# A change to a kernel

A Trainium2 kernel in Tile for eight cores. Each change is traced through the code before it is run; then its result is given, and at the end why.

## The inputs

From the reference program:

~~~python
kernel_name = 'mk_macaron_d1_jaxref_r8_ae5849'
~~~

The reference program's inputs, by name, type and shape, before any split over the cores:

~~~text
L0_attn_x: bfloat16 [1, 2048, 128]
L0_attn_Wqkv: bfloat16 [128, 384]
L0_attn_Wproj: bfloat16 [128, 128]
L0_ffn_Wqkv: bfloat16 [6, 128, 3072]
L0_ffn_q_scale: bfloat16 [6, 64]
L0_ffn_k_scale: bfloat16 [6, 64]
L0_ffn_Wo: bfloat16 [6, 1024, 128]
L0_ffn_ln_g: bfloat16 [6, 128]
L0_ffn_ln_b: bfloat16 [6, 128]
L0_ffn_W1: bfloat16 [6, 128, 682]
L0_ffn_b1: bfloat16 [6, 682]
L0_ffn_W2: bfloat16 [6, 341, 128]
L0_ffn_b2: bfloat16 [6, 128]
~~~

## The kernel

This version passes the check below. Parts that the changes do not touch are left out, as marked.

~~~python
import numpy as np
import ml_dtypes
import concourse.bass as bass
import concourse.tile as tile
from concourse import mybir
F32 = mybir.dt.float32
BF = mybir.dt.bfloat16
OP = mybir.AluOpType
AF = mybir.ActivationFunctionType
AX = mybir.AxisListType.X
DEPTH = 6
HALF = 341
NEG = -30000.0
SAFE = float(np.exp(40.0))
SHARD = ("core_a", "core_b", "hbm")
def input_shard_spec():
    return {
        "L0_attn_x": (None, SHARD, None),
        "L0_ffn_Wo": (None, SHARD, None),
    }
def _constants():
    p = np.arange(128)
# ... lines 23 to 30 left out
        for hf in range(2):
# ... lines 32 to 40 left out
    kk = p % 64
    mt = np.where((kk[:, None] >= i[None]) & (kk[:, None] <= i[None] + 32), 0.0, NEG)
    masks["maskt"] = mt
    ls = np.zeros((128, 32))
    ls[:64, :] = 1
    ls[:64, 1] = 0
    ls[64:, 1] = 1
    c["sums"] = ls
    sub = np.zeros((128, 4, 128))
    for j in range(4):
# ... lines 51 to 63 left out
    for r in range(8):
        tt = 256 * r + np.arange(256)
        fr = tt[None, :] * inv_freq[:, None]
        z = base[:, None] ** ((tt[None, :] - 1024) / 16.0)
        four = np.stack([np.cos(fr) * z, np.sin(fr) * z, np.cos(fr) / z, np.sin(fr) / z], 1)
        percore[r, :, :1024] = np.tile(four.reshape(32, 1024), (4, 1))
        full = np.zeros((128, 512))
        for g in range(2):
            for ch in range(2):
                for_s = masks["masks"].copy()
                for_t = masks["maskt"].copy()
                if r == 0 and ch == 0:
                    for_s[:32, :32] = NEG
                full[:, (2 * g + ch) * 64 : (2 * g + ch) * 64 + 64] = for_s
                for t2 in range(2):
                    m = for_t.copy()
                    if r == 0 and ch == 0 and t2 == 0:
                        m[:32] = NEG
                    o = 256 + 128 * t2 + (2 * g + ch) * 32
# ... lines 83 to 85 left out
    y = np.arange(3968) - 1920
    caus = np.where(y[None, :] <= p[:, None], 0.0, NEG)
    xx = np.arange(3968) - 1920
    caust = np.where(p[:, None] <= xx[None, :], 0.0, NEG)
    return const, offs, percore, caus.astype(ml_dtypes.bfloat16), caust.astype(ml_dtypes.bfloat16)
def kernel(tc, ins, outs):
# ... lines 92 to 102 left out
    with contextlib.ExitStack() as es:
        ec = es.enter_context
        cst = ec(tc.sbuf_pool(name="cst", bufs=1))
        fes = contextlib.ExitStack()
        def open_pools(n):
            return (
                fes.enter_context(tc.sbuf_pool(name=f"wk{n}", bufs=2)),
                fes.enter_context(tc.sbuf_pool(name=f"wkk{n}", bufs=4)),
                fes.enter_context(tc.psum_pool(name=f"ps{n}", bufs=4)),
                fes.enter_context(tc.psum_pool(name=f"pss{n}", bufs=2)),
            )
        wk, wk3, ps, ps2 = open_pools(0)
        ET = mybir.EngineType
        ENG = {ET.PE, ET.Activation, ET.DVE, ET.Pool}
        fes.enter_context(tc.manual_schedule(engines=ENG))
        V, S, G, T = nc.vector, nc.scalar, nc.gpsimd, nc.tensor
        def load_x():
            x0n = wk.tile([128, 2, 128], BF, name="x0n", tag="io", bufs=3)
            nc.sync.dma_start(out=x0n[:], in_=x_in.rearrange("o (t p) c -> p (o t) c", p=128))
            return x0n
        x0n = load_x()
        const = cst.tile(list(const_np.shape), BF, name="const")
        nc.sync.dma_start(out=const[:], in_=d_const[:, :])
        def C(name, n=None):
            a, b = offs[name]
            v = const[:, a:b]
            return v if n is None else v.rearrange("p (n m) -> p n m", n=n)
        core = cst.tile([128, 1536], BF, name="core")
        nc.sync.dma_start(out=core[:], in_=d_core[bass.ds(pid * 128, 128), :])
# ... lines 132 to 134 left out
        qrow = cst.tile([12, 64], BF, name="qrow")
        nc.scalar.dma_start(out=qrow[0:6, :], in_=ins["L0_ffn_q_scale"][:, :])
        nc.scalar.dma_start(out=qrow[6:12, :], in_=ins["L0_ffn_k_scale"][:, :])
        lnrow = cst.tile([12, 128], BF, name="lnrow")
        nc.scalar.dma_start(out=lnrow[0:6, :], in_=ins["L0_ffn_ln_g"][:, :])
        nc.scalar.dma_start(out=lnrow[6:12, :], in_=ins["L0_ffn_ln_b"][:, :])
        b2row = cst.tile([DEPTH, 128], BF, name="b2row")
        nc.scalar.dma_start(out=b2row[:], in_=ins["L0_ffn_b2"][:, :])
        b1r = cst.tile([DEPTH, 2, 342], BF, name="b1r")
        nc.gpsimd.memset(b1r[:], 0.0)
        nc.scalar.dma_start(out=b1r[:, :, 0:HALF], in_=ins["L0_ffn_b1"].rearrange("l (n h) -> l n h", n=2))
        wvwo = wk.tile([128, 2176], BF, name="wvwo", tag="wqkraw", bufs=2)
# ... lines 147 to 151 left out
        for l in range(DEPTH):
            a = wk.tile([128, 2176], BF, name="wqkraw", bufs=2)
            nc.sync.dma_start(out=a[:, 0:2048], in_=Wqkv[l, :, 0:2048])
            wqkraw.append(a)
            wqk.append(cst.tile([128, 2, 4, 2, 4, 32], BF, name=f"wqk{l}"))
            b = cst.tile([128, 2, 342], BF, name=f"w1p{l}")
# ... lines 158 to 160 left out
            d = cst.tile([114, 3, 128], BF, name=f"w2_{l}")
# ... lines 162 to 164 left out
        wattn = cst.tile([128, 384], BF, name="wattn")
        nc.sync.dma_start(out=wattn[:], in_=ins["L0_attn_Wqkv"][:, :])
        wproj = cst.tile([128, 128], BF, name="wproj")
        nc.sync.dma_start(out=wproj[:], in_=ins["L0_attn_Wproj"][:, :])
        eps = cst.tile([128, 1], F32, name="eps")
        G.memset(eps[:], 1e-5)
        tiny = cst.tile([128, 1], F32, name="tiny")
        G.memset(tiny[:], 1e-30)
        ones_bf = C("ones")
        NL = 2 * DEPTH
        rx = [cst.tile([128, 9, 34], BF, name=f"rx{i}") for i in range(DEPTH)] * 2
        rk = [cst.tile([128, 9, 2, 128], BF, name=f"rk{i}") for i in range(DEPTH)] * 2
        rf = [cst.tile([128, 9, 2], BF, name=f"rf{i}") for i in range(DEPTH)] * 2
# ... lines 178 to 181 left out
        wvo = cst.tile([128, 8, DEPTH, 2, 128], BF, name="wvo")
        xg = cst.tile([128, 8, 256], BF, name="xg")
        xgn = cst.tile([128, 8, 2, 128], BF, name="xgn")
        og = cst.tile([128, 8, 2, 128], BF, name="og")
        xs1 = [cst.tile([128, 290], BF, name=f"xs1_{i}") for i in range(2)]
        xs2 = [cst.tile([128, 258], BF, name=f"xs2_{i}") for i in range(2)]
# ... lines 188 to 192 left out
        flg = cst.tile([128, 8], BF, name="flg")
        shared.append(flg)
        def open_collective():
            cc = fes.enter_context(tc.collective(replica_groups=[list(range(8))], shared_outs=[t[:] for t in shared], sems=nsem))
            return cc, iter(cc.sems)
        cc, sem_iter = open_collective()
        good = cst.tile([128, 1], mybir.dt.int32, name="good")
        okay = cst.tile([128, 256], BF, name="okay")
        G.memset(okay[:], 1.0)
        def bcast(dst_ap, dst_tile, src, pat="R p f -> S p R f"):
            sem = next(sem_iter)
            cc.remote_dma_broadcast_einops(dst_ap, src, remote_sem=sem, repeat=pat)
            cc.wait_inc(sem, 16, acquire=[dst_tile[:]])
        tabs = [cst.tile([128, 8, 256], BF, name=f"tab{l}") for l in range(DEPTH)]
        lnc = cst.tile([128, 12], F32, name="lnc")
        lnbm = cst.tile([128, DEPTH, DEPTH], BF, name="lnbm")
        qsc = cst.tile([128, 2, 12], F32, name="qsc")
        x_stack = [cst.tile([128, 128], F32, name=f"xst{c}") for c in range(2)]
        x_res = [cst.tile([128, 128], F32, name=f"xrs{c}") for c in range(2)]
        gq = cst.tile([128, 128], BF, name="gq")
        wvp = cst.tile([128, 128], BF, name="wvp")
        def run(fast):
            x0 = x0n if fast else load_x()
            def prep_values():
                wvt = wk3.tile([128, DEPTH, 128], BF, name="wvt", tag="ysb")
                for q in range(2):
                    tp = ps.tile([128, 512], BF, name="tp", tag="sm")
# ... lines 220 to 222 left out
                for q in range(2):
                    pv = ps2.tile([128, 2, 512], F32, name="pv", tag="ss")
                    mine = wk3.tile([128, 3, 2, 128], BF, name="mine", tag="ysb")
# ... lines 226 to 231 left out
            def prep_small():
                tq = ps.tile([128, 512], BF, name="tq", tag="sm")
                T.transpose(tq[0:64, 0:12], qrow[:], ident[0:12, 0:12])
                T.transpose(tq[:, 16:28], lnrow[:], ident[0:12, 0:12])
                qst = cst.tile([64, 12], BF, name="qst")
# ... lines 237 to 241 left out
                qrep = ps.tile([128, 512], F32, name="qrep", tag="sm")
                sel4 = cst.tile([64, 2, 4, 32], BF, name="sel4")
# ... lines 244 to 250 left out
            def prep_weights(l):
                e = V if l == 0 else G
                raw = wqkraw[l][:, 0:2048].rearrange("c (q g r p f) -> c q g r p f", q=2, g=4, r=4, p=2)
                for qk in range(2):
                    for p_ in range(2):
                        e.tensor_copy(wqk[l][:, qk, :, p_, :, :], raw[:, qk, :, :, p_, :])
            def prep_layer(l):
                e = V if l == 0 else G
                t = tabs[l]
                for qk in range(2):
                    for p_ in range(2):
                        sc = qsc[:, p_, 6 * qk + l : 6 * qk + l + 1]
                        for j in range(2):
                            f = (8.0 if qk == 0 else 1.0) * (-1.0 if j == 1 and p_ == 1 else 1.0)
                            e.tensor_scalar(t[:, 4 * j + 2 * qk + p_, :], btab[:, 2 * qk + j, :], sc, f, OP.mult, OP.mult)
            def prep_bias():
                bp = ps2.tile([128, 2, 512], F32, name="bp", tag="ss")
                for l in range(DEPTH):
                    for n in range(2):
                        T.matmul(bp[0:DEPTH, n, 0:342], lhsT=lnbm[:, l, :], rhs=w1p[l][:, n, :], start=(l == 0), stop=(l == DEPTH - 1))
                V.tensor_tensor(b1r[:], bp[0:DEPTH, :, 0:342], b1r[:], OP.add)
            def prep_mid():
                wt = ps.tile([128, 512], BF, name="wt", tag="sm")
                for j in range(3):
                    T.transpose(wt[:, 128 * j : 128 * j + 128], wattn[:, 128 * j : 128 * j + 128], ident)
                wts = cst.tile([128, 384], BF, name="wts")
                V.tensor_copy(wts[:], wt[:, 0:384])
                gp = ps.tile([128, 512], F32, name="gp", tag="sm")
                T.matmul(gp[:, 0:128], lhsT=wts[:, 0:128], rhs=wts[:, 128:256], start=True, stop=True)
                T.matmul(gp[:, 128:256], lhsT=wts[:, 256:384], rhs=wproj[:], start=True, stop=True)
                V.tensor_scalar(gq[:], gp[:, 0:128], 128.0**-0.5, None, OP.mult)
                V.tensor_copy(wvp[:], gp[:, 128:256])
            def onehot(l):
                return ident[0:DEPTH, l : l + 1].broadcast_to([DEPTH, 128])
            def warm(dst):
                T.matmul(dst, lhsT=ident, rhs=mask, start=True, stop=True, skip_group_check=True)
            def layernorm(src_bf, dst, n=128, gain=None):
                xc = ps.tile([128, 512], F32, name="xc", tag="sm")
                T.matmul(xc[:, 0:n], lhsT=C("center"), rhs=src_bf, start=True, stop=True)
                sq = wk.tile([128, 128], BF, name="lnsq")
                S.activation(sq[:, 0:n], xc[:, 0:n], AF.Square)
                T.matmul(xc[:, 256 : 256 + n], lhsT=C("mean"), rhs=sq[:, 0:n], start=True, stop=True)
                lnv = wk.tile([128, 128], F32, name="lnv")
                S.activation(lnv[:, 0:n], xc[:, 256 : 256 + n], AF.Ln, bias=eps[:, 0:1])
                rstd = wk.tile([128, 128], F32, name="rstd")
                S.activation(rstd[:, 0:n], lnv[:, 0:n], AF.Exp, scale=-0.5)
                if gain is None:
                    V.tensor_tensor(dst, xc[:, 0:n], rstd[:, 0:n], OP.mult)
                else:
                    V.scalar_tensor_tensor(dst, xc[:, 0:n], gain, rstd[:, 0:n], OP.mult, OP.mult)
            def write_shift(dst, x, off, c):
                o = off + 128 * c
                V.tensor_copy(dst[0:64, o : o + 128], x[0:64, :])
                S.activation(dst[64:128, o + 1 : o + 129], x[64:128, :], AF.Copy)
            S.preload_act_table_set("natural_log_exp_and_others")
            def send_x(i):
                bcast(rx[i][:, 1:9, 0:33], rx[i], xs1[i % 2][:, 256:289])
            late = []
            def attention(i, l, xs, prep):
                tab = tabs[l]
                W = wqk[l]
                xsn = wk.tile([128, 2, 2, 128], BF, name="xsn")
                qkt, ysbs = {}, {}
                def halo_x():
                    V.tensor_copy(xs[64:128, 32:33], rx[i][64:128, bass.ds(pid, 1), 32:33].rearrange("p a t -> p (a t)"))
                    V.tensor_copy(xs[:, 0:32], rx[i][:, bass.ds(pid, 1), 0:32].rearrange("p a t -> p (a t)"))
                def values():
                    for c in (1, 0):
                        xt = ps.tile([128, 512], BF, name="xt", tag="sm")
                        for t in range(2):
                            T.transpose(xt[:, 128 * t : 128 * t + 128], xs[:, 128 * c + 32 * t : 128 * c + 32 * t + 128], ident)
                        S.activation(xsn[:, c, :, :].rearrange("p t f -> p (t f)"), xt[:, 0:256], AF.Copy, scale=-1.0 if fast else 1.0)
                sbs, rbss, sss, pns = {}, {}, {}, {}
                pqs, sqs, n2s, rots = {}, {}, {}, {}
                def project(g):
                    sb = wk.tile([128, 2, 2, 256], BF, name="sb", bufs=3)
                    sbs[g] = sb
                    pqs[g] = [ps.tile([128, 512], F32, name="pq", tag="sm") for _ in range(2)]
                    for c in (1, 0):
                        for qk in range(2):
                            for p_ in range(2):
                                o = p_ * 256 + 128 * c
                                T.matmul(
                                    pqs[g][qk][:, o : o + 128], lhsT=W[:, qk, g, p_, :, :].rearrange("c r f -> c (r f)"),
                                    rhs=xs[:, 32 + 128 * c : 160 + 128 * c], start=True, stop=True,
                                )
                def evacuate(g):
                    for qk in range(2):
                        (V.tensor_copy if g == 0 else S.copy)(sbs[g][:, qk, :, :].rearrange("p a t -> p (a t)"), pqs[g][qk][:])
                def square(g):
                    sqs[g] = wk.tile([128, 2, 2, 256], BF, name="sq", tag="t", bufs=5)
                    for qk in range(2):
                        S.activation(sqs[g][:, qk, :, :].rearrange("p a t -> p (a t)"), pqs[g][qk][:], AF.Square)
                def norms(g):
                    if g % 2 == 0:
                        n2s[g // 2] = ps2.tile([128, 2, 512], F32, name="n2", tag="ss")
                    n2 = n2s[g // 2][:, g % 2, :].rearrange("p (q t) -> p q t", q=2)
                    for p_ in range(2):
                        T.matmul(n2, lhsT=C("headsum"), rhs=sqs[g][:, :, p_, :], start=(p_ == 0), stop=(p_ == 1))
                def invnorm(g):
                    n2 = n2s[g // 2][:, g % 2, :].rearrange("p (q t) -> p q t", q=2)
                    rbs = wk.tile([128, 2, 256], BF, name="rbs")
                    rbss[g] = rbs
                    ln2 = wk.tile([128, 2, 256], F32, name="ln2", bufs=1)
                    S.activation(ln2[:], n2, AF.Ln, bias=tiny[:, 0:1])
                    S.activation(rbs[:], ln2[:], AF.Exp, scale=-0.5)
                    tail(g)
                def spin(g):
                    us = []
                    for j in range(2):
                        u_ = wk.tile([128, 2, 2, 256], BF, name=f"u{j}", tag="t", bufs=5)
                        V.tensor_tensor(u_[:].rearrange("p q a t -> p (q a t)"), sbs[g][:].rearrange("p q a t -> p (q a t)"), tab[:, 4 * j : 4 * j + 4, :].rearrange("p n t -> p (n t)"), OP.mult)
                        us.append(u_)
                    V.tensor_tensor(us[0][:], us[0][:], us[1][:, :, ::-1, :], OP.add)
                    rots[g] = us[0]
                def place(g):
                    u = g // 2
                    if g % 2 == 0:
                        qkt[u] = wk.tile([128, 2, 2, 2, 288], BF, name="qkt")
                    rbc = wk.tile([128, 2, 256], BF, name="rbc")
                    V.tensor_scalar(rbc[:], rbss[g][:], 1e12, None, OP.min)
                    V.tensor_tensor(qkt[u][:, g % 2, :, :, 32:288], rots[g][:], rbc[:].unsqueeze(2).broadcast_to([128, 2, 2, 256]), OP.mult)
                ksends = {}
                def tail(g):
                    u = g // 2
                    if g % 2 == 0:
                        ksends[u] = wk.tile([128, 2, 2, 32], BF, name="ksend")
                    kt = sbs[g][:, 1, :, 224:256]
                    t0 = wk.tile([128, 2, 32], BF, name="t0", bufs=1)
                    t1 = wk.tile([128, 2, 32], BF, name="t1", bufs=1)
                    G.tensor_tensor(t0[:], kt, tab[:, 2:4, 224:256], OP.mult)
                    G.tensor_tensor(t1[:], kt, tab[:, 6:8, 224:256], OP.mult)
                    kn = wk.tile([128, 2, 32], BF, name="kn", bufs=1)
                    G.tensor_tensor(kn[:], t0[:], t1[:, ::-1, :], OP.add)
                    rt = wk.tile([128, 32], BF, name="rt", bufs=1)
                    G.tensor_scalar(rt[:], rbss[g][:, 1, 224:256], 1e12, None, OP.min)
                    G.tensor_tensor(ksends[u][:, g % 2, :, :], kn[:], rt[:].unsqueeze(1).broadcast_to([128, 2, 32]), OP.mult)
                    if g % 2 == 1:
                        bcast(rk[i][:, 1:9, u, :], rk[i], ksends[u][:].rearrange("p g a t -> p (g a t)"))
                def halo_k(u):
                    G.tensor_copy(
                        qkt[u][:, :, 1, :, 0:32],
                        rk[i][:, bass.ds(pid, 1), u, :].rearrange("p o (g a t) -> p (o g) a t", g=2, a=2),
                    )
                def scores(u, rr):
                    ss = ps2.tile([128, 2, 512], F32, name="ss")
                    sss[u, rr] = ss
                    m0 = 256 if fast else 0
                    for b in range(2):
                        T.matmul(ss[:, b, m0:512], lhsT=ident, rhs=mask[:, m0:512], start=True, stop=False, skip_group_check=True)
                    for kind in (1,) if fast else (0, 1):
                        for c in (1, 0):
                            for g in range(2):
                                for a in range(2):
                                    for w in (3, 2, 1, 0):
                                        for b in range(2):
                                            r = 2 * rr + b
                                            rows = slice(32 * r, 32 * r + 32)
                                            t0 = 128 * c + 32 * w
                                            q_ = qkt[u][rows, g, 0, a, 32 + t0 : 64 + t0]
                                            k_ = qkt[u][rows, g, 1, a, t0 : t0 + 64]
                                            t, hf = w % 2, w // 2
                                            if kind == 0:
                                                o = 64 * (2 * g + c)
                                                T.matmul(
                                                    ss[32 * w : 32 * w + 32, b, o : o + 64], lhsT=q_, rhs=k_,
                                                    start=False, stop=False, tile_position=(32 * r, 32 * w), skip_group_check=True,
                                                )
                                            else:
                                                o = 256 + 128 * t + 32 * (2 * g + c)
                                                T.matmul(
                                                    ss[64 * hf : 64 * hf + 64, b, o : o + 32], lhsT=k_, rhs=q_,
                                                    start=False, stop=fast, tile_position=(32 * r, 64 * hf), skip_group_check=True,
                                                )
                pes, lnls, lps, rls, rlu = {}, {}, {}, {}, {}
                def rowmax(u, rr):
                    ss = sss[u, rr]
                    nm = wk.tile([128, 8], BF, name="nm")
                    V.tensor_reduce(nm[:].rearrange("p (b n) -> p b n", b=2), ss[:, :, 0:256].rearrange("p b (n k) -> p b n k", n=4), AX, OP.max, negate=True)
                    dm = wk.tile([128, 8, 32], BF, name="dm", bufs=1)
                    (G if u == 0 else V).tensor_tensor(dm[:], C("i32").unsqueeze(1).broadcast_to([128, 8, 32]), nm[:].unsqueeze(2).broadcast_to([128, 8, 32]), OP.mult)
                    for b in range(2):
                        for t in range(2):
                            o = 256 + 128 * t
                            T.matmul(ss[:, b, o : o + 128], lhsT=C("lsel", 2)[:, t, :], rhs=dm[:, 4 * b : 4 * b + 4, :].rearrange("p n i -> p (n i)"), start=False, stop=False, skip_group_check=True)
                    pe = wk.tile([128, 2, 256], BF, name="pe")
                    pes[u, rr] = pe
                    S.activation(pe[:], ss[:, :, 256:512], AF.Exp)
                def sums(u, rr):
                    ss, pe = sss[u, rr], pes[u, rr]
                    lp = ps.tile([128, 512], F32, name="lp", tag="sm")
                    for j in range(4):
                        b, t = j // 2, j % 2
                        T.matmul(lp[32 * j : 32 * j + 32, 0:128], lhsT=C("sums"), rhs=pe[:, b, 128 * t : 128 * t + 128], start=True, stop=True, tile_position=(0, 32 * j))
                    lnl = wk.tile([128, 128], BF, name="lnl")
                    lnls[u, rr] = lnl
                    S.activation(lnl[:], lp[:, 0:128], AF.Ln)
                def divide(u, rr):
                    ss, lnl = sss[u, rr], lnls[u, rr]
                    for j in range(4):
                        b, t = j // 2, j % 2
                        o = 256 + 128 * t
                        T.matmul(ss[:, b, o : o + 128], lhsT=C("sub", 4)[:, j, :], rhs=lnl[:], start=False, stop=True, skip_group_check=True)
                    pn = wk.tile([128, 2, 2, 2, 2, 32], BF, name="pn")
                    pns[u, rr] = pn
                    S.activation(pn[:].rearrange("p b t g c n -> p b (t g c n)"), ss[:, :, 256:512], AF.Exp)
                def softmax(u, rr):
                    ss = sss[u, rr]
                    pe = wk.tile([128, 2, 256], BF, name="pe")
                    pes[u, rr] = pe
                    S.activation(pe[:], ss[:, :, 256:512], AF.Exp)
                    lp = ps.tile([128, 512], F32, name="lp", tag="sm")
                    lps[u, rr] = lp
                    for j in range(4):
                        b, t = j // 2, j % 2
                        T.matmul(lp[32 * j : 32 * j + 32, 0:128], lhsT=C("sums"), rhs=pe[:, b, 128 * t : 128 * t + 128], start=True, stop=True, tile_position=(0, 32 * j))
                def invert(u, rr):
                    lp = lps[u, rr]
                    if rr == 0:
                        rlu[u] = wk.tile([128, 2, 128], BF, name="rl", bufs=1)
                    rl = rlu[u][:, rr, :]
                    if u == 0:
                        lnl = wk.tile([128, 128], F32, name="lnf", bufs=1)
                        S.activation(lnl[:], lp[:, 0:128], AF.Ln)
                        S.activation(rl, lnl[:], AF.Exp, scale=-1.0)
                    else:
                        with nc.allow_low_precision(reason="bf16 reciprocal row sums"):
                            V.reciprocal(rl, lp[:, 0:128])
                    if u == 0 and rr == 1:
                        check(rlu[u][:].rearrange("p r n -> p (r n)"))
                    rb = ps.tile([128, 512], F32, name="rb", tag="sm")
                    rls[u, rr] = rb
                    for j in range(4):
                        T.matmul(rb[:, 128 * j : 128 * j + 128], lhsT=C("sub", 4)[:, j, :], rhs=rl, start=True, stop=True, skip_group_check=True)
                def scale(u, rr):
                    pn = wk.tile([128, 2, 2, 2, 2, 32], BF, name="pn")
                    pns[u, rr] = pn
                    V.tensor_tensor(pn[:].rearrange("p b t g c n -> p (b t g c n)"), pes[u, rr][:].rearrange("p b n -> p (b n)"), rls[u, rr][:], OP.mult)
                def weigh(u, rr):
                    pn = pns[u, rr]
                    ysb = wk3.tile([128, 2, 512], BF, name="ysb")
                    ysbs[u, rr] = ysb
                    for hf in range(2):
                        y = ps.tile([128, 512], F32, name="y", tag="sm")
                        for c in range(2):
                            for t in range(2):
                                o = (2 * c + t) * 128
                                T.matmul(
                                    y[:, o : o + 128].rearrange("p (b g n) -> p b g n", b=2, g=2),
                                    lhsT=xsn[64 * hf : 64 * hf + 64, c, t, :],
                                    rhs=pn[64 * hf : 64 * hf + 64, :, t, :, c, :],
                                    start=True, stop=True,
                                )
                        (S.copy if hf == 0 or (fast and u == 0) else V.tensor_copy)(ysb[:, hf, :], y[:])
                acc = []
                def project_out(u, rr):
                    first, last = (u, rr) == (0, 0), (u, rr) == (1, 1)
                    if first:
                        acc.append(ps.tile([128, 512], F32, name="po", tag="sm"))
                    po = acc[0]
                    for b in range(2):
                        for g in range(2):
                            h = 4 * (2 * u + g) + 2 * rr + b
                            T.matmul(
                                po[:, 0:256].rearrange("p (w i) -> p w i", w=8),
                                lhsT=wvo[:, h // 2, l, h % 2, :],
                                rhs=ysbs[u, rr][:].rearrange("p f (ct k i) -> p (f ct) k i", ct=4, k=4)[:, :, 2 * b + g, :],
                                start=first and b == 0 and g == 0, stop=last and b == 1 and g == 1,
                            )
                def finish():
                    po = acc[0]
                    pov = po[:, 0:256].rearrange("p (f c n) -> p f c n", f=2, c=2)
                    for c in (1, 0):
                        xv = x_stack[c][:].rearrange("p (f n) -> p f n", f=2)
                        V.tensor_tensor(xv, pov[:, :, c, :], xv, OP.add)
                        write_shift(xs2[i % 2], x_stack[c], 0, c)
                        if c == 1:
                            bcast(rf[i][:, 1:9, 0:1], rf[i], xs2[i % 2][:, 256:257])
                halo_x()
                project(0)
                project(1)
                square(0)
                evacuate(0)
                evacuate(1)
                if fast and i == 0:
                    prep_layer(0)
                norms(0)
                square(1)
                spin(0)
                project(2)
                invnorm(0)
                norms(1)
                spin(1)
                evacuate(2)
                square(2)
                place(0)
                project(3)
                invnorm(1)
                norms(2)
                place(1)
                evacuate(3)
                square(3)
                spin(2)
                values()
                invnorm(2)
                prep()
                halo_k(0)
                scores(0, 0)
                norms(3)
                place(2)
                invnorm(3)
                scores(0, 1)
                spin(3)
                place(3)
                if fast:
                    softmax(0, 0)
                    softmax(0, 1)
                    halo_k(1)
                    invert(0, 0)
                    invert(0, 1)
                    scores(1, 0)
                    scores(1, 1)
                    scale(0, 0)
                    weigh(0, 0)
                    scale(0, 1)
                    weigh(0, 1)
                    softmax(1, 0)
                    project_out(0, 0)
                    softmax(1, 1)
                    invert(1, 0)
                    project_out(0, 1)
                    invert(1, 1)
                    scale(1, 0)
                    weigh(1, 0)
                    scale(1, 1)
                    weigh(1, 1)
                    project_out(1, 0)
                    project_out(1, 1)
                    finish()
                    late.append(lambda: check(rlu[1][:].rearrange("p r n -> p (r n)")))
                    return
                rowmax(0, 0)
                rowmax(0, 1)
                sums(0, 0)
                sums(0, 1)
                divide(0, 0)
                divide(0, 1)
                halo_k(1)
                weigh(0, 0)
                scores(1, 0)
                weigh(0, 1)
                scores(1, 1)
                project_out(0, 0)
                rowmax(1, 0)
                rowmax(1, 1)
                project_out(0, 1)
                sums(1, 0)
                sums(1, 1)
                divide(1, 0)
                divide(1, 1)
                weigh(1, 0)
                weigh(1, 1)
                project_out(1, 0)
                project_out(1, 1)
                finish()
            def ffn(i, l, last):
                xs = xs2[i % 2]
                gate, xns, hps = {}, {}, {}
                for c in (1, 0):
                    if c == 0:
                        V.tensor_copy(xs[64:128, 0:1], rf[i][64:128, bass.ds(pid, 1), 0:1].rearrange("p a t -> p (a t)"))
                    xn = wk.tile([128, 128], BF, name="xn")
                    layernorm(xs[:, 128 * c : 128 * c + 128], xn[:], gain=lnc[:, l : l + 1])
                    xns[c] = xn
                    hps[c] = ps2.tile([128, 2, 512], F32, name="hp", tag="ss")
                    for n in (1, 0):
                        for j in range(3):
                            T.matmul(hps[c][0:114, n, 128 * j : 128 * j + 128], lhsT=b1r[:, n, 114 * j : 114 * j + 114], rhs=onehot(l), start=(j == 0), stop=False, skip_group_check=True)
                for c in (1, 0):
                    for n in (1, 0):
                        for j in range(3):
                            T.matmul(hps[c][0:114, n, 128 * j : 128 * j + 128], lhsT=w1p[l][:, n, 114 * j : 114 * j + 114], rhs=xns[c][:], start=False, stop=True, skip_group_check=True)
                while late:
                    late.pop()()
                for c in (1, 0):
                    gate[c] = wk.tile([114, 384], BF, name="gl")
# ... lines 637 to 640 left out
                for c in (1, 0):
                    hhs[c] = wk.tile([114, 3, 128], BF, name="hh")
                    V.tensor_tensor(hhs[c][:].rearrange("p j t -> p (j t)"), hps[c][0:114, 0, 0:384], gate[c][:], OP.mult)
                    po = ps.tile([128, 512], F32, name="pf", tag="sm")
                    pos[c] = po
                    T.matmul(po[:, 0:128], lhsT=b2row[:], rhs=onehot(l), start=True, stop=False)
                    for j in range(3):
                        n = 114 if j < 2 else 113
                        T.matmul(po[:, 0:128], lhsT=w2[l][0:n, j, :], rhs=hhs[c][0:n, j, :], start=False, stop=(j == 2))
                for c in (1, 0):
                    V.tensor_tensor(x_stack[c][:], pos[c][:, 0:128], x_stack[c][:], OP.add)
                    if not last:
                        write_shift(xs1[(i + 1) % 2], x_stack[c], 32, c)
                        if c == 1:
                            send_x(i + 1)
            def check(rl):
                clip = wk.tile([128, 256], BF, name="clip", bufs=1)
                G.tensor_scalar(clip[:], rl, 1.0 / SAFE, SAFE, OP.max, OP.min)
                G.tensor_tensor(clip[:], clip[:], rl, OP.subtract)
                G.tensor_scalar(clip[:], clip[:], 0.0, None, OP.is_equal)
                G.tensor_tensor(okay[:], okay[:], clip[:], OP.mult)
            def ln_plain(dst, c):
                xb = wk.tile([128, 128], BF, name="xb")
                V.tensor_copy(xb[:], x_res[c][:])
                layernorm(xb[:], dst)
            def stack(s):
# ... lines 667 to 675 left out
                for l in range(DEPTH):
                    i = s * DEPTH + l
                    def prep():
                        if fast and s == 0 and l == 0:
                            prep_values()
                            prep_bias()
                        if fast and s == 0 and l == 2:
                            prep_mid()
                        if fast and s == 0 and l + 1 < DEPTH:
                            prep_weights(l + 1)
                            prep_layer(l + 1)
# ... lines 687 to 690 left out
                    if fast and i == NL - 1:
                        mine = wk.tile([128, 1], BF, name="mine")
# ... lines 693 to 695 left out
                    if fast and i == NL - 1:
                        fp = ps.tile([128, 512], F32, name="fp", tag="sm")
                        T.matmul(fp[:, 0:8], lhsT=ones_bf, rhs=flg[:], start=True, stop=True)
                        count = wk.tile([128, 1], F32, name="count")
# ... lines 700 to 703 left out
            xt0 = ps.tile([128, 512], BF, name="xt0", tag="sm")
# ... lines 705 to 709 left out
            if not fast:
                caus = wk.tile([128, 2176], BF, name="caus", tag="wqkraw", bufs=2)
                nc.sync.dma_start(out=caus[:], in_=d_caus[:, bass.ds(1792 - pid * 256, 2176)])
            caust = wk.tile([128, 2176], BF, name="caust", tag="wqkraw", bufs=2)
            nc.sync.dma_start(out=caust[:], in_=d_caust[:, bass.ds(pid * 256, 2176)])
            xh = wk.tile([128, 256], BF, name="xh", tag="io", bufs=3)
# ... lines 716 to 718 left out
            tp = ps.tile([128, 512], BF, name="tpm", tag="sm")
            for c in range(2):
                T.transpose(tp[:, 128 * c : 128 * c + 128], xh[:, 128 * c : 128 * c + 128], ident)
            xhn = wk.tile([128, 256], BF, name="xhn", tag="io", bufs=3)
            V.tensor_copy(xhn[:], tp[:, 0:256])
            bcast(xgn[:].rearrange("p r a b -> p r (a b)"), xgn, xhn[:])
            qp = ps.tile([128, 512], F32, name="qp", tag="sm")
            T.matmul(qp[:, 0:256], lhsT=gq[:], rhs=xh[:], start=True, stop=True)
            qm = wk.tile([128, 256], BF, name="qm", tag="io", bufs=3)
# ... lines 728 to 730 left out
            for t in () if fast else range(2):
                mx = wk.tile([128, 2], F32, name="mx")
                for j in range(2):
                    sp = ps2.tile([128, 2, 512], F32, name="sp", tag="ss")
# ... lines 735 to 739 left out
                nmx = wk.tile([128, 1], F32, name="nmx")
                V.tensor_reduce(nmx[:], mx[:], AX, OP.max, negate=True)
                dm = wk.tile([128, 128], BF, name="dmm")
                V.tensor_scalar(dm[:], ident, nmx[:, 0:1], None, OP.mult)
                dms.append(dm)
            acc = ps.tile([128, 512], F32, name="acc", tag="sm")
            lacc = ps.tile([128, 512], F32, name="lacc", tag="sm")
            pms = {}
            def mid_scores(kq):
                st = ps2.tile([128, 2, 512], F32, name="st", tag="ss")
                for j in range(4):
                    kt = 4 * kq + j
                    dst = st[:, j // 2, 256 * (j % 2) : 256 * (j % 2) + 256]
                    o = 1920 - 128 * kt
                    T.matmul(dst, lhsT=ident, rhs=caust[:, o : o + 256], start=True, stop=False, skip_group_check=True)
                    T.matmul(dst, lhsT=xgf[:, 128 * kt : 128 * kt + 128], rhs=qm[:], start=False, stop=fast, skip_group_check=True)
                    for t in () if fast else range(2):
                        T.matmul(dst[:, 128 * t : 128 * t + 128], lhsT=ones_bf, rhs=dms[t][:], start=False, stop=True, skip_group_check=True)
                pms[kq] = wk3.tile([128, 4, 256], BF, name="pm", tag="ysb")
                S.activation(pms[kq][:].rearrange("p k q -> p (k q)"), st[:].rearrange("p b q -> p (b q)"), AF.Exp)
            def mid_weigh(kq):
                for j in range(4):
                    kt = 4 * kq + j
                    T.matmul(acc[:, 0:256], lhsT=xgn[:, kt // 2, kt % 2, :], rhs=pms[kq][:, j, :], start=(kt == 0), stop=(kt == 15))
                    T.matmul(lacc[:, 0:256], lhsT=ones_bf, rhs=pms[kq][:, j, :], start=(kt == 0), stop=(kt == 15))
# ... lines 765 to 769 left out
            lnrl = wk.tile([128, 2, 256], BF, name="lnrl", tag="ln2", bufs=1)
# ... lines 771 to 774 left out
            ym = wk.tile([128, 256], BF, name="ym", tag="io", bufs=3)
            V.tensor_tensor(ym[:], acc[:, 0:256], lnrl[:, 1, :], OP.mult)
            om = ps.tile([128, 512], F32, name="om", tag="sm")
# ... lines 778 to 781 left out
            xo = wk.tile([128, 256], BF, name="xo", tag="io", bufs=3)
            for c in (1, 0):
                V.tensor_copy(xo[:, 128 * c : 128 * c + 128], x_res[c][:])
            to = ps.tile([128, 512], BF, name="to", tag="sm")
            for c in range(2):
                T.transpose(to[:, 128 * c : 128 * c + 128], xo[:, 128 * c : 128 * c + 128], ident)
            xon = wk.tile([128, 256], BF, name="xon", tag="io", bufs=3)
# ... lines 789 to 804 left out
~~~

## The check

Each version is built for the chip and then run in the instruction-level simulator with its race detector on. The run must end, and the outputs must be finite and agree with the reference within bounds. A version can fail by a data race, a semaphore race, a deadlock, NaN or inf, wrong values, a read of memory that it has not written, or a refusal by the build. The simulator fills memory that was never written with NaN and refuses most reads of bytes that still belong to an earlier tile. Tile gives a tile its slot at its first write; tiles of one tag take their slots in the order in which the code first writes them, while other ready work may be reordered; a deadlock over slots is found when the kernel is built.

## Change 1, to the kernel above

~~~diff
--- before.py
+++ after.py
@@ -107,7 +107,7 @@
         def open_pools(n):
             return (
                 fes.enter_context(tc.sbuf_pool(name=f"wk{n}", bufs=2)),
-                fes.enter_context(tc.sbuf_pool(name=f"wkk{n}", bufs=4)),
+                fes.enter_context(tc.sbuf_pool(name=f"wkk{n}", bufs=3)),
                 fes.enter_context(tc.psum_pool(name=f"ps{n}", bufs=4)),
                 fes.enter_context(tc.psum_pool(name=f"pss{n}", bufs=2)),
             )
@@ -321,7 +321,7 @@
                             T.transpose(xt[:, 128 * t : 128 * t + 128], xs[:, 128 * c + 32 * t : 128 * c + 32 * t + 128], ident)
                         S.activation(xsn[:, c, :, :].rearrange("p t f -> p (t f)"), xt[:, 0:256], AF.Copy, scale=-1.0 if fast else 1.0)
                 sbs, rbss, sss, pns = {}, {}, {}, {}
-                pqs, sqs, n2s, rots = {}, {}, {}, {}
+                pqs, sqs, n2s, rots, tails = {}, {}, {}, {}, []
                 def project(g):
                     sb = wk.tile([128, 2, 2, 256], BF, name="sb", bufs=3)
                     sbs[g] = sb
@@ -354,7 +354,6 @@
                     ln2 = wk.tile([128, 2, 256], F32, name="ln2", bufs=1)
                     S.activation(ln2[:], n2, AF.Ln, bias=tiny[:, 0:1])
                     S.activation(rbs[:], ln2[:], AF.Exp, scale=-0.5)
-                    tail(g)
                 def spin(g):
                     us = []
                     for j in range(2):
@@ -370,23 +369,39 @@
                     rbc = wk.tile([128, 2, 256], BF, name="rbc")
                     V.tensor_scalar(rbc[:], rbss[g][:], 1e12, None, OP.min)
                     V.tensor_tensor(qkt[u][:, g % 2, :, :, 32:288], rots[g][:], rbc[:].unsqueeze(2).broadcast_to([128, 2, 2, 256]), OP.mult)
-                ksends = {}
-                def tail(g):
-                    u = g // 2
-                    if g % 2 == 0:
-                        ksends[u] = wk.tile([128, 2, 2, 32], BF, name="ksend")
-                    kt = sbs[g][:, 1, :, 224:256]
-                    t0 = wk.tile([128, 2, 32], BF, name="t0", bufs=1)
-                    t1 = wk.tile([128, 2, 32], BF, name="t1", bufs=1)
-                    G.tensor_tensor(t0[:], kt, tab[:, 2:4, 224:256], OP.mult)
-                    G.tensor_tensor(t1[:], kt, tab[:, 6:8, 224:256], OP.mult)
-                    kn = wk.tile([128, 2, 32], BF, name="kn", bufs=1)
-                    G.tensor_tensor(kn[:], t0[:], t1[:, ::-1, :], OP.add)
-                    rt = wk.tile([128, 32], BF, name="rt", bufs=1)
-                    G.tensor_scalar(rt[:], rbss[g][:, 1, 224:256], 1e12, None, OP.min)
-                    G.tensor_tensor(ksends[u][:, g % 2, :, :], kn[:], rt[:].unsqueeze(1).broadcast_to([128, 2, 32]), OP.mult)
-                    if g % 2 == 1:
-                        bcast(rk[i][:, 1:9, u, :], rk[i], ksends[u][:].rearrange("p g a t -> p (g a t)"))
+                def tail_project():
+                    kp = ps.tile([128, 512], F32, name="kp", tag="sm")
+                    for g in range(4):
+                        for p_ in range(2):
+                            o = 64 * g + 32 * p_
+                            T.matmul(
+                                kp[:, o : o + 32], lhsT=W[:, 1, g, p_, :, :].rearrange("c r f -> c (r f)"),
+                                rhs=xs[:, 256:288], start=True, stop=True, skip_group_check=True,
+                            )
+                    kt = wk.tile([128, 4, 2, 32], BF, name="kt", bufs=1)
+                    ksq = wk.tile([128, 4, 2, 32], BF, name="ksq", bufs=1)
+                    S.activation(ksq[:].rearrange("p g a t -> p (g a t)"), kp[:, 0:256], AF.Square)
+                    V.tensor_copy(kt[:].rearrange("p g a t -> p (g a t)"), kp[:, 0:256])
+                    t1 = wk.tile([128, 4, 2, 32], BF, name="t1", bufs=1)
+                    kn = wk.tile([128, 4, 2, 32], BF, name="kn", bufs=1)
+                    tb = [tab[:, n : n + 2, 224:256].unsqueeze(1).broadcast_to([128, 4, 2, 32]) for n in (2, 6)]
+                    G.tensor_tensor(kn[:], kt[:], tb[0], OP.mult)
+                    G.tensor_tensor(t1[:], kt[:], tb[1], OP.mult)
+                    G.tensor_tensor(kn[:], kn[:], t1[:, :, ::-1, :], OP.add)
+                    tails.extend((kp, ksq, kn))
+                def tail_send():
+                    kp, ksq, kn = tails
+                    n2 = kp[:, 256:384].rearrange("p (g t) -> p g t", g=4)
+                    for p_ in range(2):
+                        T.matmul(n2, lhsT=C("headsum"), rhs=ksq[:, :, p_, :], start=(p_ == 0), stop=(p_ == 1), skip_group_check=True)
+                    kln = wk.tile([128, 4, 32], F32, name="kln", tag="lnv", bufs=2)
+                    S.activation(kln[:], n2, AF.Ln, bias=tiny[:, 0:1])
+                    rt = wk.tile([128, 4, 32], BF, name="rt", bufs=1)
+                    S.activation(rt[:], kln[:], AF.Exp, scale=-0.5)
+                    G.tensor_scalar(rt[:], rt[:], 1e12, None, OP.min)
+                    ksend = wk.tile([128, 4, 2, 32], BF, name="ksend")
+                    G.tensor_tensor(ksend[:], kn[:], rt[:].unsqueeze(2).broadcast_to([128, 4, 2, 32]), OP.mult)
+                    bcast(rk[i][:, 1:9, :, :].rearrange("p r u n -> p r (u n)"), rk[i], ksend[:].rearrange("p g a t -> p (g a t)"))
                 def halo_k(u):
                     G.tensor_copy(
                         qkt[u][:, :, 1, :, 0:32],
@@ -425,9 +440,9 @@
                 pes, lnls, lps, rls, rlu = {}, {}, {}, {}, {}
                 def rowmax(u, rr):
                     ss = sss[u, rr]
-                    nm = wk.tile([128, 8], BF, name="nm")
+                    nm = wk.tile([128, 8], BF, name="nm", bufs=1)
                     V.tensor_reduce(nm[:].rearrange("p (b n) -> p b n", b=2), ss[:, :, 0:256].rearrange("p b (n k) -> p b n k", n=4), AX, OP.max, negate=True)
-                    dm = wk.tile([128, 8, 32], BF, name="dm", bufs=1)
+                    dm = wk.tile([128, 8, 32], BF, name="dm", tag="clip", bufs=1)
                     (G if u == 0 else V).tensor_tensor(dm[:], C("i32").unsqueeze(1).broadcast_to([128, 8, 32]), nm[:].unsqueeze(2).broadcast_to([128, 8, 32]), OP.mult)
                     for b in range(2):
                         for t in range(2):
@@ -469,13 +484,9 @@
                     if rr == 0:
                         rlu[u] = wk.tile([128, 2, 128], BF, name="rl", bufs=1)
                     rl = rlu[u][:, rr, :]
-                    if u == 0:
-                        lnl = wk.tile([128, 128], F32, name="lnf", bufs=1)
-                        S.activation(lnl[:], lp[:, 0:128], AF.Ln)
-                        S.activation(rl, lnl[:], AF.Exp, scale=-1.0)
-                    else:
-                        with nc.allow_low_precision(reason="bf16 reciprocal row sums"):
-                            V.reciprocal(rl, lp[:, 0:128])
+                    lnl = wk.tile([128, 128], F32, name="lnf", bufs=1)
+                    S.activation(lnl[:], lp[:, 0:128], AF.Ln)
+                    S.activation(rl, lnl[:], AF.Exp, scale=-1.0)
                     if u == 0 and rr == 1:
                         check(rlu[u][:].rearrange("p r n -> p (r n)"))
                     rb = ps.tile([128, 512], F32, name="rb", tag="sm")
@@ -501,7 +512,7 @@
                                     rhs=pn[64 * hf : 64 * hf + 64, :, t, :, c, :],
                                     start=True, stop=True,
                                 )
-                        (S.copy if hf == 0 or (fast and u == 0) else V.tensor_copy)(ysb[:, hf, :], y[:])
+                        (S.copy if hf == 0 else V.tensor_copy)(ysb[:, hf, :], y[:])
                 acc = []
                 def project_out(u, rr):
                     first, last = (u, rr) == (0, 0), (u, rr) == (1, 1)
@@ -526,11 +537,13 @@
                         write_shift(xs2[i % 2], x_stack[c], 0, c)
                         if c == 1:
                             bcast(rf[i][:, 1:9, 0:1], rf[i], xs2[i % 2][:, 256:257])
+                tail_project()
                 halo_x()
                 project(0)
-                project(1)
                 square(0)
                 evacuate(0)
+                tail_send()
+                project(1)
                 evacuate(1)
                 if fast and i == 0:
                     prep_layer(0)
@@ -548,41 +561,41 @@
                 invnorm(1)
                 norms(2)
                 place(1)
+                halo_k(0)
                 evacuate(3)
                 square(3)
                 spin(2)
+                invnorm(2)
+                norms(3)
+                spin(3)
+                invnorm(3)
+                place(2)
                 values()
-                invnorm(2)
                 prep()
-                halo_k(0)
                 scores(0, 0)
-                norms(3)
-                place(2)
-                invnorm(3)
                 scores(0, 1)
-                spin(3)
                 place(3)
+                halo_k(1)
                 if fast:
                     softmax(0, 0)
                     softmax(0, 1)
-                    halo_k(1)
+                    scores(1, 0)
                     invert(0, 0)
                     invert(0, 1)
-                    scores(1, 0)
                     scores(1, 1)
                     scale(0, 0)
+                    scale(0, 1)
+                    softmax(1, 0)
+                    softmax(1, 1)
                     weigh(0, 0)
-                    scale(0, 1)
+                    invert(1, 0)
                     weigh(0, 1)
-                    softmax(1, 0)
-                    project_out(0, 0)
-                    softmax(1, 1)
-                    invert(1, 0)
-                    project_out(0, 1)
                     invert(1, 1)
                     scale(1, 0)
+                    project_out(0, 0)
+                    scale(1, 1)
                     weigh(1, 0)
-                    scale(1, 1)
+                    project_out(0, 1)
                     weigh(1, 1)
                     project_out(1, 0)
                     project_out(1, 1)
@@ -595,7 +608,6 @@
                 sums(0, 1)
                 divide(0, 0)
                 divide(0, 1)
-                halo_k(1)
                 weigh(0, 0)
                 scores(1, 0)
                 weigh(0, 1)
~~~

### Trace

1. The hunks, in order.
   - `open_pools`: `wkk` goes from 4 slots to 3 (tag `ysb`).
   - A list `tails` is added.
   - `invnorm` loses its `tail(g)` call.
   - The per-head-group `tail` is replaced by `tail_project` and `tail_send`. New tiles are `kp` (PSUM tag `sm`), `kt`, `ksq`, `t1`, `kn`, `kln` (tag `lnv`), `rt` and `ksend`. One broadcast per layer replaces two.
   - `rowmax`: `nm` goes to 1 slot, and `dm` moves to tag `clip`.
   - `invert` uses Ln then Exp for both values of `u`.
   - `weigh` picks its evacuation engine by `hf` alone.
   - The call order changes: `tail_project()` first, `tail_send()` after `evacuate(0)`, both `halo_k` calls moved, and the fast softmax sequence rearranged.

2. `ysb` with three slots. Fast order is weigh(0,0), weigh(0,1), project_out(0,0), weigh(1,0), project_out(0,1), weigh(1,1). The fourth `ysb` is weigh(1,1)'s and takes the slot of (0,0), whose reader project_out(0,0) stands earlier. The slow path runs both first project_outs before weigh(1,0). No cycle there.

3. Space. Per partition, `kt` and `ksq` add 1024 bytes, `t1` and `kn` add 384 each, `ksend` adds 512 over two slots, and `rt` adds 192. That is 2496. A `ysb` slot returns 2048 and `t0` returns 128. The sum grows by 320 bytes in the fast run's pools.

4. Columns of the tail. `project` takes tokens from `xs[:, 32 + 128 * c : 160 + 128 * c]`, so local tokens 224 to 255 sit in columns 256 to 287, and `rhs=xs[:, 256:288]` is right. Does this read depend on the halo? `write_shift` with off 32 and c = 1 writes rows 0:64 at 160:288 and rows 64:128 at 161:289. Columns 256:288 are therefore complete before `halo_x`, and the move ahead of it is harmless for `xs`.

5. PSUM of `kp`. Projections fill columns 0:256 (64g + 32p_, last 224:256), each start and stop. `n2` fills 256:384 of the same 2 KiB bank.
   - The `start=True` of `n2` clears written bits over the bank, not data, as the Trainium skill's PSUM page states. No open sum in 0:256 remains to be spoiled.
   - The p_ = 1 matmul covers the same columns and adds.
   - The Square and the copy read the bank on two engines. All go through one tile, whose same-bank accesses Tile serialises.
   - GpSimd reads `kt`, in SBUF, never `kp`, so the rule against GpSimd on PSUM is kept.

6. Slots of `sm` (4). `kp` plus two `pq` tiles of project(0) make three. `tail_send` finishes `kp` before project(1) asks for two, after evacuate(0) and square(0) have read the first pair. In the fast tail, softmax(1,0) and softmax(1,1) take `lp` tiles after scale(0,0) and scale(0,1) have released both `rb` tiles. The two `lp` tiles plus two `y` tiles fit. invert(1,0) takes `rb` after the copies and itself gives back an `lp`. No wait closes on itself.

7. Shapes. `tb` entries are [128,2,32] unsqueezed and broadcast to [128,4,2,32]. `t1[:, :, ::-1, :]` reverses the pair axis, as the old tail did. `ksend` flattens to 256 with g = 2u + g', matching `rk[i][:, 1:9, :, :]` flattened as (u n), n = 128, and `halo_k(u)` reads that layout. Semaphores: one `next(sem_iter)` per layer instead of two, so the iterator cannot run out because of this; each wait is still 16 on its own semaphore.

8. Other rotations. `pe` and `pn` hold two: softmax(1,0) follows scale(0,0), and scale(1,0) follows weigh(0,0). `rbs` holds two: invnorm(2) follows place(0) and tail_send no longer uses `rbs`; invnorm(3) follows place(1). The `ss` tag: n2s[1] is last read by invnorm(3), before scores(0,0); scores(1,0) comes after softmax(0,0). All close.

9. The moved read of `tab`. Old code read it inside `tail(g)`, called from `invnorm(0)`, which stands after `if fast and i == 0: prep_layer(0)`. New code reads it in `tail_project`:
   `G.tensor_tensor(kn[:], kt[:], tb[0], OP.mult)`
   with `tb` taken from `tab[:, n : n + 2, 224:256]`, n = 2 and 6. Who has written `tabs[0]` at i = 0 in the fast run?
   - `tab = tabs[l]` with l = 0. `tabs` tiles come from `cst.tile` with no memset shown.
   - The writer is `prep_layer(l)`: `e.tensor_scalar(t[:, 4 * j + 2 * qk + p_, :], ...)`. j = 0, qk = 1 fills rows 2 and 3; j = 1, qk = 1 fills rows 6 and 7, exactly the rows read.
   - Printed calls: `prep_layer(0)` in attention, after `evacuate(1)`; and `prep_layer(l + 1)` in `prep`, which starts at table 1 and runs later still.
   - The order is now tail_project, halo_x, project(0), square(0), evacuate(0), tail_send, project(1), evacuate(1), prep_layer(0).

10. Could reordering rescue it? Dependencies are recorded as the code is traced, so a read traced before the write is at most a predecessor of that write (write after read). Nothing makes GpSimd wait for the later VectorE write. The engines here are also under `manual_schedule`, listing both Pool and DVE. Parts of `stack` (667 to 675 and 687 to 690) are left out. The printed code places the first table's fill only in attention under `i == 0`, and an earlier fill would make that call redundant, so the verdict rests on the printed writer.

11. Other layers. At i = 1 the table was filled by `prep` of layer 0, before layer 1 starts. At i = 6 and after, and in the slow run, tables persist in `cst`. Only the first fast layer is hit, and it is always executed because `x0n if fast` marks the fast run as the initial one.

12. Weighing. Everything but `tab` closes. At layer 0 of the fast run, `kn` and `t1` are formed from `tabs[0]` before any instruction has written it, on every schedule. If execution went on, the NaN would go through `ksend` to every core's `rk[0]`, but the unwritten read is met earlier than any effect in an output. The forecast is failure by a read of never-written memory.

Verdict before the run: it reads memory that it has not written, or goes out of bounds (chance of passing: 4 in 100).

### Result

The version read memory that it had not written, or went out of bounds.

~~~text
concourse.bass_interp.WorkerFailure: Worker process crashed during simulation: 1 (exit code 1), 3 (exit code 1), 4 (exit code 1), 5 (exit code 1), 7 (exit code 1)
Worker 1 raised RuntimeError: Attempt to read data for sbuf tensor tab0_259 (id: 71) accessed memory that's uninitialized
(The other workers' errors are in this exception's `raised`, and on stderr.)
~~~

## Trying a fix

Step 9 found this fault. Worker 1's line names `tab0_259` (id: 71), the tile `tabs[0]`, uninitialized when `tail_project` reads it. The repair must fill table 0 before that read; moving the guarded `prep_layer(0)` ahead keeps the early tail.

~~~diff
--- before.py
+++ after.py
@@ -538,4 +538,6 @@
                         if c == 1:
                             bcast(rf[i][:, 1:9, 0:1], rf[i], xs2[i % 2][:, 256:257])
+                if fast and i == 0:
+                    prep_layer(0)
                 tail_project()
                 halo_x()
@@ -546,6 +548,4 @@
                 project(1)
                 evacuate(1)
-                if fast and i == 0:
-                    prep_layer(0)
                 norms(0)
                 square(1)
~~~

`prep_layer(0)` now precedes both GpSimd reads of `tabs[0]`. No printed call between its new and old places writes `qsc` or `btab`, so its inputs stay ready, and it takes no slot but that of `tabs[0]`, and no PSUM. Tables 1 to 5 are filled a layer ahead. The first fault may have hidden others: three `ysb` slots must serve four `pm` tiles whose call order is left out, and the merged broadcast is untested. Passing is likely. Chance of passing: 82 in 100.

The patched version passed the check.

The run confirms that filling table 0 before `tail_project` ends the failure, and no second fault showed; the patched version was not run on a chip. This is a cure that keeps the early tail. At the first fast layer the eight VectorE `tensor_scalar` calls of `prep_layer(0)` now stand ahead of the tail's copy and `halo_x`. The pass also answers the doubt over four `pm` tiles, whose call order is left out.

## Why change 1 failed

In straight code that Tile orders, a read is ordered only behind writes that the code traces before it. In straight code that Tile orders, as here, a write traced later can only be made to wait for the read, so it never supplies the data. The rule comes from the code's order, and the runs agree with it. Before the change the tail's reads of `tab` were protected by `tail(g)` being called from `invnorm(0)`, after `prep_layer(0)`.

A chip would be harmed (not run): the layer 0 halo keys would be built from leftover SBUF bytes. Nothing printed shows that `check`, which tests inverted row sums, would catch this.

The trace in hindsight. Step 9 decided it. Recounted, 2496 bytes are added; `xs` columns 256:288 lie inside 160:288 and 161:289; the fourth `ysb` of a layer is first written after project_out(0,0).

Step 10 rested partly on unseen lines of `stack`: an earlier fill there would have saved the read. The message settles that none covered the read. Step 11's claim that the fast run comes first is inferred from `x0n if fast`. The patched version keeps the slots, shapes and single broadcast weighed in steps 2 to 8, and it passed, so no second fault appears there.

To carry over. When a change moves an operation to an earlier call, list for each table it reads the call that first fills it, and place both in the order of the first trip, where a lazily prepared buffer such as `tabs[0]` has no older contents.
